# A change to a kernel

A Trainium2 kernel in Tile. Each change is traced through the code before it is run; then its result is given, and at the end why.

## The kernel

This version passes the check below. Parts that the changes do not touch are left out, as marked.

~~~python
import math
from contextlib import ExitStack
import concourse.bass as bass
import concourse.tile as tile
from concourse import mybir
from concourse.bass import ts
from concourse.masks import make_identity
from concourse._compat import with_exitstack
FP = mybir.dt.float32
I32 = mybir.dt.int32
AF = mybir.ActivationFunctionType
ALU = mybir.AluOpType
AX = mybir.AxisListType
PSUM = bass.MemoryType.PSUM
P = 128
EPS = 1e-5
L2_EPS = 1e-12
HEADS = 16
# ... lines 19 to 37 left out
):
    nc = tc.nc
    B, N, D = x.shape
    DC = D // P
    T = B * N
    NT = T // P
# ... lines 44 to 46 left out
    QB = 512
    QT = QB // P
    NBLK = T // QB
    NJ = N // P
    PAIR = 2
    E = router.shape[1]
    I2 = w1.shape[2]
    I = I2 // 2
    FC = E * I // P
    IR = I - P
    TOP = 2
    SETS = ((0, (NBLK - 1) * QT), ((NBLK - 1) * QT, NT))
    FULL = -((E * (P - 1) - TOP * SETS[0][1] * P) // P)
    ONES = TOP * SETS[0][1] + E
    ALL = (TOP * NT * P + E * (P - 1)) // P
    PARTS = 3
    xt = x.rearrange("b (t p) d -> p (b t) d", p=P)
    ot = out.rearrange("b (t p) d -> p (b t) d", p=P)
    const = ctx.enter_context(tc.tile_pool(name="const", bufs=1))
    keep = ctx.enter_context(tc.tile_pool(name="keep", bufs=1))
    xs = keep.tile([P, NT, D], FP, name="xs")
    WEIGHT, TO, BATCH, ROW = D, D + 1, D + 2, D + 4
    rows = keep.tile([P, NT, ROW], FP, name="rows")
    hT = rows[:, :, :D].rearrange("p t (c q) -> p t c q", q=P)
    chosen = keep.tile([P, NT, TOP, E], FP, name="chosen")
    share = keep.tile([P, NT], FP, name="share")
    place = keep.tile([P, NT, TOP], FP, name="place")
    place_i = keep.tile([P, NT, TOP], I32, name="place_i")
    second_to = keep.tile([P, NT], I32, name="second_to")
    at_w1 = keep.tile([P, ALL], I32, name="at_w1")
    at_w2 = keep.tile([P, ALL], I32, name="at_w2")
    wkv_sb = const.tile([P, DC, 2 * DH], FP, name="wkv_sb")
    wq_sb = const.tile([P, DC, HID], FP, tag="wq", name="wq_sb")
    wout_sb = const.tile([P, HEADS, D], FP, name="wout_sb")
    rt_sb = const.tile([P, DC, E], FP, name="rt_sb")
    cT_sb = const.tile([P, DC, B], FP, name="cT_sb")
    gn_col = const.tile([P, DC], FP, name="gn_col")
# ... lines 84 to 88 left out
    for t in range(QT):
        nc.sync.dma_start(out=xs[:, t, :], in_=xt[:, t, :])
# ... lines 91 to 93 left out
    for t in range(QT, TPB):
        nc.sync.dma_start(out=xs[:, t, :], in_=xt[:, t, :])
    nc.sync.dma_start(out=wq_sb[:, :, QB:], in_=wq_in[:, :, QB:])
    nc.sync.dma_start(out=wmod_sb[:, :, 2 * D :], in_=wmod_in[:, :, 2 * D :])
    nc.sync.dma_start(out=xs[:, TPB:, :], in_=xt[:, TPB:, :])
    nc.sync.dma_start(out=wout_sb, in_=wout.rearrange("(h p) n -> p h n", p=P))
    nc.sync.dma_start(out=rt_sb, in_=router.rearrange("(c p) e -> p c e", p=P))
    ident = const.tile([P, P], FP, name="ident")
    make_identity(nc, ident)
    ones = const.tile([P, P], FP, name="ones")
    nc.vector.memset(ones, 1.0)
    before = const.tile([P, P], FP, name="before")
    nc.gpsimd.affine_select(
# ... lines 107 to 117 stand in the diff
    gb = const.tile([P, B, D], FP, name="gb")
    one_cb = const.tile([P, D], FP, name="one_cb")
    sb = const.tile([P, D], FP, name="sb")
    latest = {}
    def rsqrt(out, src, scale, add):
        nc.gpsimd.tensor_scalar(out, src, scale, add, ALU.mult, ALU.add)
        latest["pool"] = nc.gpsimd.tensor_tensor(
            out, out, minus_half[:, : out.shape[1]], ALU.pow
        ).ins
    def statistics(pool, rows, n, name):
        mv = pool.tile([P, QT, 2], FP, tag="mv", name=f"mv_{name}")[:, :n, :]
        for i, row in enumerate(rows):
            st = pool.tile([P, 6], FP, tag="st", name=f"st_{name}_{i}")
# ... lines 131 to 135 left out
    dram = ctx.enter_context(tc.tile_pool(name="dram", bufs=1, space=bass.MemoryType.DRAM))
    sorted_x = dram.tile([ALL * P, ROW], FP, name="sorted_x")
    results = dram.tile([(TOP * NT + ALL) * P, D], FP, name="results")
    class Scattered:
        def __init__(self, name):
            self.name, self.all = name, []
        def alone(self, ins, reason, keep=()):
            tc.declare_no_dep(ins, group=self.name, keep=keep, reason=reason)
            tc.add_to_no_dep_group(self.name, ins)
        def add(self, ins):
            self.alone(ins.ins, "each writes rows of its own")
            self.all.append(ins.ins)
        def read(self, ins, n):
            assert n <= len(self.all)
            self.alone(ins.ins, "the others write other rows", self.all[:n])
            for s in self.all[:n]:
                tc.add_manual_dep(
                    ins.ins,
                    s.name,
                    mybir.DependencyInfo(mybir.DependencyClass.Sync, mybir.DependencyReason.DATA),
                    reason="reads what they wrote",
# ... lines 157 to 163 stand in the diff
        work = attn.enter_context(tc.tile_pool(name="work", bufs=2))
        small = attn.enter_context(tc.tile_pool(name="small", bufs=4))
        ps_s = attn.enter_context(tc.tile_pool(name="ps_s", bufs=3, space=PSUM))
        ps_o = attn.enter_context(tc.tile_pool(name="ps_o", bufs=2, space=PSUM))
        ps_m = attn.enter_context(tc.tile_pool(name="ps_m", bufs=3, space=PSUM))
        gout_bc = work.tile([P, QT, D], FP, tag="proj", name="gout_bc", bufs=1)[:, 0, :]
        nc.sync.dma_start(out=gout_bc, in_=g_out.partition_broadcast(P))
        sc = small.tile([P, DC, B], FP, tag="sc", name="sc", bufs=1)
        nc.scalar.activation(sc, cT_sb, AF.Silu)
        scb = work.tile([P, DC, B, P], FP, tag="scb", name="scb", bufs=1)
        nc.vector.tensor_copy(scb, sc.unsqueeze(3).to_broadcast([P, DC, B, P]))
        def mod_row(b, lo, n, name):
            ps = ps_m.tile([P, 2 * D], FP, tag="mm", name=f"{name}_{b}")
            for c in range(DC):
                nc.tensor.matmul(
                    ps[:, :n],
# ... lines 180 to 184 left out
            return ps
        def modulate_in(b):
            ps = mod_row(b, 0, 2 * D, "s_c")
            nc.vector.tensor_scalar(one_ca[:, b, :], ps[:, D:], 1.0, None, ALU.add)
            nc.scalar.copy(sa[:, b, :], ps[:, :D])
        def gate(dst, b, lo, name):
            ps = mod_row(b, lo, D, name)
            g = work.tile([P, D], FP, tag="h", name=f"g_{name}{b}")
            nc.vector.tensor_copy(g, ps[:, :D])
            mag = work.tile([P, D], FP, tag="z", name=f"mag_{name}{b}")
            nc.vector.scalar_tensor_tensor(mag, g, -1.0, g, ALU.mult, ALU.max)
            nc.vector.tensor_scalar(mag, mag, 0.25, None, ALU.max)
            nc.vector.tensor_scalar(g, g, 0.0, 2.0, ALU.is_ge, ALU.mult)
            nc.vector.scalar_tensor_tensor(dst, g, -1.0, mag, ALU.add, ALU.mult)
        def gate_a(b):
            gate(gg[:, b, :], b, 2 * D, "ga")
            nc.vector.tensor_tensor(gg[:, b, :], gg[:, b, :], gout_bc, ALU.mult)
        def gate_b(b):
            gate(gb[:, b, :], b, 5 * D, "gb")
        def modulate_moe(b):
            ps = mod_row(b, 3 * D, 2 * D, "s_b")
            nc.vector.tensor_scalar(one_cb, ps[:, D:], 1.0, None, ALU.add)
            nc.scalar.copy(sb, ps[:, :D])
        def tables():
# ... lines 209 to 214 stand in the diff
                nc.vector.tensor_copy(rows[:, :, TO].bitcast(I32), second_to)
                nc.vector.tensor_scalar(second_to, second_to, 1, None, ALU.add)
                for b in range(B):
                    nc.vector.memset(rows[:, b * TPB : (b + 1) * TPB, BATCH:], float(b))
        def clear_sorted():
            zero = work.tile([P, ROW], FP, tag="h", name="zero")
            nc.vector.memset(zero, 0.0)
            by_tile = sorted_x.rearrange("(m p) d -> p m d", p=P)
            nc.sync.dma_start(out=by_tile, in_=zero.unsqueeze(1).to_broadcast([P, ALL, ROW]))
            nobody = work.tile([P, ALL, 1], I32, tag="z", name="nobody")
            nc.gpsimd.iota(nobody, [[P, ALL]], base=TOP * NT * P, channel_multiplier=1)
            with nc.allow_non_contiguous_dma(reason="one number of each row"):
                nc.sync.dma_start(out=by_tile[:, :, TO : TO + 1].bitcast(I32), in_=nobody)
        w1_at = []
        def load_w1():
            w1_sb = keep.tile([P, E, DC, I2], FP, tag="w1", name="w1_sb")
# ... lines 231 to 233 left out
            w1_at.append(w1_sb)
        def load_w2():
            w2s = const.tile([P, E, 2, D], FP, tag="wq", name="w2s")
# ... lines 237 to 240 left out
            w1_at.append(w2s)
        kT = big.tile([P, T], FP, name="kT")
        vs = big.tile([P, NT, DH], FP, name="vs")
        def normalised(src, n, scale, name):
            return scaled(src, n, lengths(src, n, scale, name), name)
        def lengths(src, n, scale, name):
            sq = work.tile([P, n, DH], FP, tag="sq", name=f"sq_{name}", bufs=1)
            rn = small.tile([P, n], FP, tag="rn", name=f"rn_{name}")
            nc.scalar.activation(sq, src, AF.Square)
            nc.vector.tensor_reduce(rn, sq, AX.X, ALU.add)
            rsqrt(rn, rn, 1.0 / ROOT_SCALE**2, L2_EPS / (scale * ROOT_SCALE) ** 2)
            return rn
        def scaled(src, n, rn, name):
            vn = work.tile([P, n, DH], FP, tag=f"vn{n}", name=f"vn_{name}")
            latest["multiplied"] = nc.vector.tensor_tensor(
                vn, src, rn.unsqueeze(2).to_broadcast([P, n, DH]), ALU.mult
            ).ins
            return vn
        z_of, kn_of = {}, {}
        def norm_in(t, h, mv, rs, i):
            b = t // TPB
            nc.vector.scalar_tensor_tensor(
                h, xs[:, t, :], mv[:, i, 0:1], one_ca[:, b, :], ALU.subtract, ALU.mult
            )
            nc.vector.scalar_tensor_tensor(
                h, h, rs[:, i : i + 1], sa[:, b, :], ALU.mult, ALU.add
            )
        def norm_again(t, h, mv, rs, i):
            z = work.tile([P, D], FP, tag="z", name=f"z_{t}")
            nc.vector.tensor_scalar(
                z, h, mv[:, i, 0:1], rs[:, i : i + 1], ALU.subtract, ALU.mult
            )
            z_of[t] = z
        def transposed(t, both):
            z = z_of.pop(t)
# ... lines 276 to 278 left out
            for c in range(DC):
                if both and c:
                    nc.vector.tensor_scalar(
                        hT[:, t, c, :], tp[:, c, :], gn_col[:, c : c + 1], None, ALU.mult
# ... lines 283 to 300 left out
        def key_lengths(tiles, kvs):
            rn = small.tile([P, QT], FP, tag="rn", name=f"rnk_{tiles[0]}")[:, : len(tiles)]
            for i, kv in enumerate(kvs):
                sq = work.tile([P, HG, DH], FP, tag="sq", name=f"sqk_{tiles[i]}", bufs=1)
# ... lines 305 to 307 left out
        def normalised_keys(tiles, kvs, rn):
            for i, kv in enumerate(kvs):
                kn = work.tile([P, DH], FP, tag="vn1", name=f"vnk_{tiles[i]}")
                nc.vector.tensor_scalar(kn, kv[:, 0, :], rn[:, i : i + 1], None, ALU.mult)
                kn_of[tiles[i]] = kn
        def prep_norm(t):
            mv, rs = statistics(small, [xs[:, t, :]], 1, f"p{t}")
# ... lines 315 to 323 left out
        def prep_key(t):
            kp = ps_m.tile([P, P], FP, tag="mm", name=f"kp_{t}")
            nc.tensor.transpose(kp, kn_of.pop(t), ident)
            nc.scalar.copy(kT[:, ts(t, P)], kp)
        HG = QB // DH
        NG = HEADS // HG
        CW = P // HG
        class Queries:
# ... lines 332 to 336 left out
            def make(self, pool=ps_m, tag="mm"):
                g, i = self.units.pop(0)
# ... lines 339 to 348 left out
            def turn(self, only_act=False):
                g, i, qn = self.made.pop(0)
                tp = ps_m.tile([P, HG, P], FP, tag="mm", name=f"qp_{self.blk}_{i}_{g}")
                for j in range(HG):
                    nc.tensor.transpose(tp[:, j, :], qn[:, j, :], ident)
                if i == 0:
                    self.group(g)
                dst = self.groups[g][:, :, ts(i, P)]
                if i % 2 and not only_act:
                    nc.vector.tensor_copy(dst, tp)
                else:
                    nc.scalar.copy(dst, tp)
# ... lines 361 to 366 left out
        def attention(blk, q, steps, besides):
            b = blk * QB // N
            sums, outs, probs = {}, {}, {}
# ... lines 370 to 378 left out
            def gather(h, j):
                p = probs.pop((h, j))
                if j == 0:
                    outs[h] = ps_o.tile([P, QB], FP, tag="o", name=f"o_{blk}_{h}")
                    sums[h] = work.tile(
# ... lines 384 to 389 left out
                if j:
                    first = probs.pop(h) if j == 1 else sums[h]
# ... lines 392 to 394 left out
            def close(h0):
# ... lines 396 to 408 left out
                for i in range(HG):
                    wide = work.tile(
                        [P, QB], FP, tag="wide", name=f"wide_{blk}_{h0 + i}", bufs=HG
                    )
                    nc.sync.dma_start(out=wide, in_=spread[i, :].partition_broadcast(P))
                    nc.vector.tensor_tensor(
                        q.head(h0 + i), q.head(h0 + i), wide, ALU.mult
# ... lines 416 to 419 left out
            for n, (h, j) in enumerate(steps):
                for f in besides.pop(n, ()):
# ... lines 422 to 427 left out
            assert not besides
            return lambda: close(HEADS - HG)
        def project(blk, q, last, o, between):
            def done(i, g):
                for f in between.get((i, g), ()):
                    f()
            def heads(ps, i, lo, hi):
                for h in range(lo, hi):
                    nc.tensor.matmul(
                        ps,
# ... lines 438 to 442 left out
            first = HEADS - HG
            ps = [ps_m.tile([P, D], FP, tag="mm", name=f"pr_{blk}_{i}") for i in range(2)]
            heads(ps[0], 0, 0, 3)
            last()
            heads(ps[0], 0, 3, first)
            heads(ps[1], 1, 0, first)
            for i in range(2):
                heads(ps[i], i, first, HEADS)
                nc.scalar.copy(o[:, i, :], ps[i])
                done(i, NG - 1)
            for i in range(2, QT):
                ps = ps_m.tile([P, D], FP, tag="mm", name=f"pr_{blk}_{i}")
                for g in range(NG):
                    heads(ps, i, g * HG, (g + 1) * HG)
                    if g == NG - 1:
                        nc.scalar.copy(o[:, i, :], ps)
                    done(i, g)
        class Settle:
            def __init__(self, blk):
                self.blk = blk
                self.o = work.tile([P, QT, D], FP, tag="proj", name=f"proj_{blk}", bufs=1)
                self.of_o, self.of_x, self.rT = [None] * QT, [None] * QT, [None] * QT
                self.ls = keep.tile([P, QT, E], FP, tag="ls", name=f"ls_{blk}")
# ... lines 466 to 468 left out
            def moments(self, rows, i0, name):
                n = len(rows)
                mv, rs = statistics(self.small, rows, n, f"{name}{self.blk}_{i0}")
# ... lines 472 to 474 left out
            def residual(self, i0, i1):
                blk, o = self.blk, self.o
                b = blk * QB // N
                t0 = blk * QT
                for i in range(i0, i1):
                    nc.vector.tensor_scalar(
                        o[:, i, :], o[:, i, :], *self.of_o[i], ALU.subtract, ALU.mult
                    )
                    nc.vector.tensor_tensor(o[:, i, :], o[:, i, :], gg[:, b, :], ALU.mult)
                at = xs[:, t0 + i0 : t0 + i1, :]
                nc.vector.tensor_tensor(at, at, o[:, i0:i1, :], ALU.add)
            def norms(self, i0, i1):
                t0 = self.blk * QT
                self.of_x[i0:i1] = self.moments([xs[:, t0 + i, :] for i in range(i0, i1)], i0, "x")
# ... lines 489 to 492 left out
            def turn(self, i):
                t = self.blk * QT + i
                row = rows[:, t, :D]
                mean, rs = self.of_x[i]
                nc.vector.scalar_tensor_tensor(
                    row, xs[:, t, :], mean, one_cb, ALU.subtract, ALU.mult
                )
                nc.vector.scalar_tensor_tensor(row, row, rs, sb, ALU.mult, ALU.add)
                tp = self.psum.tile([P, DC, P], FP, tag=self.tag, name=f"tp2_{t}")
                for c in range(DC):
                    nc.tensor.transpose(tp[:, c, :], row[:, ts(c, P)], ident)
                self.rT[i] = self.wide.tile([P, DC, P], FP, tag="h", name=f"rT_{t}")
                nc.scalar.copy(self.rT[i], tp)
            def logits(self, i):
                rT = self.rT[i]
                lg = self.psum.tile([P, E], FP, tag=self.tag, name=f"lg_{self.blk}_{i}")
                for c in range(DC):
                    nc.tensor.matmul(
                        lg, rT[:, c, :], rt_sb[:, c, :], start=(c == 0), stop=(c == DC - 1)
                    )
                nc.vector.tensor_copy(self.ls[:, i, :], lg)
            def weights(self):
                blk, ls = self.blk, self.ls
                t0 = blk * QT
                def wide(a):
                    return a.unsqueeze(2).to_broadcast([P, QT, E])
                def largest(k):
                    m = self.small.tile([P, QT], FP, tag="m", name=f"m_{blk}_{k}")
                    at = chosen[:, t0 : t0 + QT, k, :]
                    nc.vector.tensor_reduce(m, ls, AX.X, ALU.max)
                    nc.vector.tensor_tensor(at, ls, wide(m), ALU.is_equal)
                    nc.vector.tensor_tensor(
                        at, at, rank.unsqueeze(1).to_broadcast([P, QT, E]), ALU.mult
                    )
                    r = self.small.tile([P, QT], FP, tag="r", name=f"r_{blk}_{k}")
                    nc.vector.tensor_reduce(r, at, AX.X, ALU.max)
                    nc.vector.tensor_tensor(at, at, wide(r), ALU.is_equal)
                    return m, at
# ... lines 531 to 536 stand in the diff
                nc.vector.tensor_scalar(p1, e2, 1.0, None, ALU.add)
                nc.vector.reciprocal(p1, p1)
                nc.vector.tensor_tensor(e2, e2, p1, ALU.mult)
        filled = keep.tile([P, E], FP, name="filled")
        nc.vector.memset(filled, 0.0)
        full = keep.tile([P, E], FP, name="full")
        end = keep.tile([P, PARTS, E], FP, name="end")
        limit = keep.tile([P, E], FP, name="limit")
        below = keep.tile([P, E], FP, name="below")
        above = keep.tile([P, E], FP, name="above")
        def count(blk, work, psum, tag):
            t0 = blk * QT
            n = QT * TOP
            pairs = chosen[:, t0 : t0 + QT].rearrange("p t k e -> p (t k) e")
            ps = psum.tile([P, 2, n, E], FP, tag=tag, name=f"count_{blk}")
            for i, m in enumerate((before, ones)):
                nc.tensor.matmul(
                    ps[:, i].rearrange("p n e -> p (n e)"),
                    m,
                    pairs.rearrange("p n e -> p (n e)"),
# ... lines 557 to 586 stand in the diff
            pairs = chosen[:, t0:t1].rearrange("p t k e -> p (t k) e")
            number = place[:, t0:t1].rearrange("p t k -> p (t k)")
            def of_expert(table, name):
                each = work.tile([P, n, E], FP, tag="h", name=f"each_{name}_{i}")
                nc.vector.tensor_tensor(
                    each, pairs, table.unsqueeze(1).to_broadcast([P, n, E]), ALU.mult
                )
# ... lines 594 to 608 stand in the diff
            nc.vector.tensor_tensor(
                past,
                counts[:, m0:m1].unsqueeze(2).to_broadcast([P, n, k]),
                end[:, :parts].rearrange("p a e -> p (a e)").unsqueeze(1).to_broadcast([P, n, k]),
                ALU.is_ge,
            )
            owner = work.tile([P, n], FP, tag="z", name=f"owner_{m0}")
            nc.vector.tensor_reduce(owner, past, AX.X, ALU.add)
            nc.vector.tensor_scalar(owner, owner, float(k - 1), None, ALU.min)
            part = work.tile([P, n], FP, tag="h", name=f"part_{m0}")
            for a in range(1, parts):
                nc.vector.tensor_scalar(
                    part, owner, float(E), -float(E), ALU.is_ge, ALU.mult
                )
# ... lines 623 to 633 stand in the diff
            nc.vector.tensor_tensor(
                end[:, 1], end[:, 1], end[:, 0, E - 1 : E].to_broadcast([P, E]), ALU.add
            )
            nc.vector.tensor_scalar(limit, full, float(P), None, ALU.mult)
            nc.vector.tensor_tensor(below, end[:, 0], full, ALU.subtract)
# ... lines 639 to 665 stand in the diff
                out_offset=bass.IndirectOffsetOnAxis(ap=to, axis=0),
                in_=rows[:, t, :],
                in_offset=None,
            )
            into_x.add(ins)
        def scatter_some(k, t, n):
            to = work.tile([P, HG, DH], I32, tag="sq", name=f"to_{k}_{t}", bufs=1)[:, 0, :n]
            nc.vector.tensor_copy(to, place_i[:, t : t + n, k])
            for i in range(n):
                scatter(to[:, i : i + 1], t + i)
        def choose_second(t0, t1):
            nc.gpsimd.tensor_copy(rows[:, t0:t1, WEIGHT], share[:, t0:t1])
            nc.gpsimd.tensor_copy(rows[:, t0:t1, TO].bitcast(I32), second_to[:, t0:t1])
        def warm(n, name):
            ps = ps_m.tile([P, QB], FP, tag="mm", name=f"warm_{name}")
            for _ in range(n):
                nc.tensor.matmul(
                    ps.rearrange("p (a b) -> p a b", b=P),
                    ones,
                    ones.unsqueeze(1).to_broadcast([P, QB // P, P]),
# ... lines 686 to 690 left out
        def some_queries(tiles, h0):
            u = ps_s.tile([P, PAIR, PAIR, DH], FP, tag="s", name=f"q_{tiles[0]}_{h0}")
            for i, t in enumerate(tiles):
                for c in range(DC):
                    nc.tensor.matmul(
                        u[:, i].rearrange("p h d -> p (h d)"),
                        hT[:, t, c, :],
                        wq_sb[:, c, h0 * DH : (h0 + PAIR) * DH],
# ... lines 699 to 702 left out
        def turn_some(tiles, h0, vn):
            tp = ps_m.tile([P, PAIR, PAIR, P], FP, tag="mm", name=f"qp_{tiles[0]}_{h0}")
            for h in range(PAIR):
                for i in range(PAIR):
                    nc.tensor.transpose(tp[:, h, i, :], vn[:, i * PAIR + h, :], ident)
            dst = q.groups[0][:, h0 : h0 + PAIR, tiles[0] * P : (tiles[0] + PAIR) * P]
            nc.scalar.copy(dst.rearrange("p h (i k) -> p h i k", k=P), tp)
        low, high = [list(range(t, t + PAIR)) for t in range(0, QT, PAIR)]
        def first_norm(tiles, mv, rs):
            both = work.tile([P, QB], FP, tag="p", name=f"h_{tiles[0]}", bufs=4)
            hs = [both[:, ts(i, D)] for i in range(PAIR)]
            for i, t in enumerate(tiles):
                norm_in(t, hs[i], mv, rs, i)
            return hs
        def second_norm(tiles, hs, mv, rs):
            for i, t in enumerate(tiles):
                norm_again(t, hs[i], mv, rs, i)
        middle, last = [list(range(t, t + PAIR)) for t in range(QT, TPB, PAIR)]
# ... lines 721 to 726 left out
        with tc.manual_schedule(engines=engines):
            warm(3, "a")
            x_low = statistics(small, [xs[:, t, :] for t in low], PAIR, "p_low")
            x_high = statistics(small, [xs[:, t, :] for t in high], PAIR, "p_high")
            modulate_in(0)
            none = small.tile([P, 1], FP, name="none", bufs=1)
            nc.scalar.activation(none, ones[:, 0:1], AF.Exp)
            warm(7, "b")
            h_low = first_norm(low, *x_low)
            n_low = statistics(small, h_low, PAIR, "n_low")
            h_high = first_norm(high, *x_high)
            second_norm(low, h_low, *n_low)
            n_high = statistics(small, h_high, PAIR, "n_high")
# ... lines 740 to 746 left out
            x_mid = statistics(small, [xs[:, t, :] for t in middle], PAIR, "p_mid")
# ... lines 748 to 759 left out
            both = work.tile([P, QB], FP, tag="p", name="h_mid", bufs=4)
            h_mid = [both[:, ts(i, D)] for i in range(PAIR)]
# ... lines 762 to 766 left out
            q_more = some_queries(low, PAIR)
            n_mid = statistics(small, h_mid, PAIR, "n_mid")
# ... lines 769 to 777 left out
        def norms_of_last():
            with tc.issue_after(anchor):
                x_last = statistics(small, [xs[:, t, :] for t in last], PAIR, "p_last")
                h_last = []
                for i, t in enumerate(last):
                    h = work.tile([P, D], FP, tag="h", name=f"h_{t}")
                    norm_in(t, h, *x_last, i)
                    h_last.append(h)
                n_last = statistics(small, h_last, PAIR, "n_last")
                second_norm(last, h_last, *n_last)
        def on_tensor(f, *a):
            with tc.issue_after(latest["tensor"]):
                f(*a)
        def turn_rows(tiles):
            for t in tiles:
                transposed(t, False)
        def keys_of(tiles):
            kvs = [key_value(t, ps_m, "mm") for t in tiles]
            for t, kv in zip(tiles, kvs):
                value(t, kv)
            normalised_keys(tiles, kvs, key_lengths(tiles, kvs))
        def turn_keys(tiles):
            for t in tiles:
                prep_key(t)
        def finish_low():
            turn_some(low, PAIR, normalised(q_more, HG, SCALE, "q_more"))
        def make_rest():
            made["rest"] = normalised(some_queries(high, PAIR), HG, SCALE, "q_rest")
        def turn_rest():
            turn_some(high, PAIR, made["rest"])
        FIRST = ((0, NJ // 2), (NJ // 2, NJ // 2 + PAIR), (NJ // 2 + PAIR, NJ))
        settle = None
        for blk in range(NBLK):
# ... lines 811 to 816 left out
            def at(h, j, f, *a):
                besides[h * NJ + j].append(lambda: f(*a))
            after = Queries(blk + 1) if blk + 1 < NBLK else None
            for h in range(HEADS):
                src = q if h < HEADS - HG else after
                if src is not None:
                    late = (11, 8, 5, 1)[h] if not blk and h < HG else 0
                    at(h, late, src.make)
                    at(h, late + 4, src.turn)
            if settle is not None:
                for i in range(QT):
# ... lines 828 to 833 stand in the diff
                at(0, 0, on_tensor, turn_rows, middle)
                at(0, 1, on_tensor, keys_of, middle)
                at(0, 3, finish_low)
                at(0, 5, on_tensor, turn_keys, middle)
                at(0, 5, on_tensor, turn_rows, last)
                at(0, 6, on_tensor, keys_of, last)
                at(1, 2, on_tensor, turn_keys, last)
# ... lines 841 to 853 left out
            if blk == NBLK - 1:
                at(QT + 2, 2, place_first, work)
                times = [(k, t) for k in range(TOP) for t in range(0, SETS[0][1], 3)]
                for n, (k, t) in enumerate(times):
                    if k and not t:
                        at(QT + 3 + n, 2, choose_second, *SETS[0])
                    at(QT + 3 + n, 3, scatter_some, k, t, 3)
                at(HEADS - HG + 1, 0, load_w2)
            for t in range(TPB, NT):
# ... lines 863 to 868 left out
            settle = Settle(blk)
            between = {}
            if after is None:
                between = {
                    (1, NG - 1): [lambda: settle.all_norms(0, 2)],
                    (2, NG - 1): [lambda: settle.all_norms(2, 3)],
                    (3, 1): [lambda: settle.turn(0)],
                    (3, 2): [lambda: settle.logits(0), lambda: settle.turn(1)],
                    (3, 3): [lambda: settle.logits(1)],
                }
            project(blk, q, last, settle.o, between)
            if after is not None:
                settle.all_norms(0, QT)
            q = after
        w1_sb, w2s = w1_at
    with ExitStack() as moe:
        NEXT = 5
        me = moe.enter_context(tc.tile_pool(name="me", bufs=1))
        mg = moe.enter_context(tc.tile_pool(name="mg", bufs=3))
# ... lines 888 to 894 stand in the diff
        TURNS = 3
        acts = [mg.tile([P, 2 * P], FP, name=f"sact_{i}", bufs=1) for i in range(TURNS)]
        for a in acts:
            nc.gpsimd.memset(a[:, I:], 0.0)
        w1_flat = w1_sb.rearrange("p e c i -> p (e c i)")
        w2_flat = w2s.rearrange("p e c d -> p (e c d)")
        last = (E - 1) * DC * I2
# ... lines 902 to 904 left out
        class Sorted:
            def __init__(self, m):
                self.m = m
                if m < EARLY + NEXT:
                    pool = mx if m < EARLY else me
# ... lines 910 to 913 left out
                into_x.read(load, TOP * (SETS[0][1] if m < FULL else NT))
            def turn(self):
                m = self.m
                tp = ps_t.tile([P, DC, P], FP, tag="t", name=f"xp_{m}")
                for c in range(DC):
                    nc.tensor.transpose(tp[:, c, :], self.x[:, ts(c, P)], ident)
                self.xT = mg.tile([P, DC, P], FP, tag="xT", name=f"xT_{m}")
                nc.scalar.copy(self.xT, tp)
            def up(self):
                m = self.m
                at = nc.values_load(
# ... lines 925 to 928 left out
                    skip_runtime_bounds_check_because="the expert's number is clamped",
# ... lines 930 to 939 left out
                g = mg.tile([P, I], FP, tag="g", name=f"sg_{m}")
                nc.scalar.activation(g, u[:, :I], AF.Silu)
                self.act = acts[m % TURNS]
                nc.vector.tensor_tensor(self.act[:, :I], g, u[:, I:], ALU.mult)
            def turn_back(self):
                m = self.m
                tp = ps_t.tile([P, 2, P], FP, tag="t", name=f"ap_{m}")
                for c in range(2):
                    nc.tensor.transpose(tp[:, c, :], self.act[:, ts(c, P)], ident)
                self.actT = mg.tile([P, 2, P], FP, tag="sactT", name=f"sactT_{m}")
                nc.scalar.copy(self.actT, tp)
            def down(self):
                m = self.m
                at = nc.values_load(
                    at_w2[0:1, m : m + 1],
                    engines=[mybir.EngineType.PE],
                    min_val=0,
                    max_val=(E - 1) * 2 * D,
                    skip_runtime_bounds_check_because="the expert's number is clamped",
                )
                y = ps_y.tile([P, D], FP, tag="y", name=f"sy_{m}")
                for c in range(2):
                    nc.tensor.matmul(
                        y,
                        self.actT[:, c, :],
                        w2_flat[:, c * D :][:, bass.ds(at, D)],
                        start=(c == 0),
                        stop=(c == 1),
                    )
                ysb = mg.tile([P, D], FP, tag="ysb", name=f"ysb_{m}", bufs=5)
                self.evicted = nc.vector.scalar_tensor_tensor(
                    ysb, y, self.x[:, WEIGHT : WEIGHT + 1], self.gate, ALU.mult, ALU.mult
                )
                ins = nc.gpsimd.indirect_dma_start(
                    out=results,
                    out_offset=bass.IndirectOffsetOnAxis(
                        ap=self.x[:, TO : TO + 1].bitcast(I32), axis=0
                    ),
                    in_=ysb,
                    in_offset=None,
                )
                self.scattered = ins.ins
                into_results.add(ins)
            def gates(self):
                if self.m >= ONES:
                    self.gate = gb[:, B - 1, :]
                    return
                self.gate = mg.tile([P, D], FP, tag="gate", name=f"gate_{self.m}")
                nc.vector.scalar_tensor_tensor(
                    self.gate, gb_more, self.x[:, BATCH : BATCH + 1], gb[:, 0, :],
                    ALU.mult, ALU.add,
                )
        def fetch(t):
            y = row_buffer(f"y_{t}").rearrange("p (k d) -> p k d", k=TOP)
            load = nc.sync.dma_start(
                out=y,
                in_=results[TOP * t * P : TOP * (t + 1) * P, :].rearrange(
                    "(p k) d -> p k d", k=TOP
                ),
# ... lines 999 to 1025 stand in the diff
            for f in late.get(m, ()):
                f()
            if m < ALL:
# ... lines 1029 to 1059 stand in the diff
    import concourse.bacc as bacc
    from concourse.bass_utils import run_bass_kernel_spmd
    w2 = np.asarray(inputs["L0_ffn_w2"])
    laid = [
        ("x", inputs["L0_attn_x"]),
        ("g_norm", inputs["L0_attn_g_norm"]),
        ("wq", inputs["L0_attn_Wq"]),
        ("wkv", inputs["L0_attn_Wkv"]),
# ... lines 1068 to 1077 left out
    for name, a in laid:
        a = np.ascontiguousarray(a)
        arrays[f"in_{name}_dram"] = a
        args.append(
# ... lines 1082 to 1086 left out
    args.append(
# ... lines 1088 to 1095 left out
~~~

## The check

Each version is built for the chip and then run in the instruction-level simulator with its race detector on. The run must end, and the outputs must be finite and agree with the reference within bounds. A version can fail by a data race, a semaphore race, a deadlock, NaN or inf, wrong values, a read of memory that it has not written, or a refusal by the build. The simulator fills memory that was never written with NaN and refuses most reads of bytes that still belong to an earlier tile. Tile gives a tile its slot at its first write; tiles of one tag take their slots in the order in which the code first writes them, while other ready work may be reordered; a deadlock over slots is found when the kernel is built. The race detector takes semaphore waits and drains, with what follows from them, as order. Queue order serves between TensorE's matmuls and transposes, except in the row-tile case below; on another engine it does not order a compute instruction's write after an earlier compute instruction's read, whatever the distance. It also counts as data races, when nothing orders them, two engines on one PSUM bank and 32-partition quadrant, reads included; two matmuls from different row tiles of one tiling mode into one bank and quadrant; and two Pool instructions in which different Q7 cores both read or both write the same 16 partitions, the cores being counted from each operand's start partition. A wait on an engine's compute instruction covers its earlier compute instructions. Most reads of SBUF or PSUM bytes last written under another tensor's name are refused, padding included.

## Change 1, to the kernel above

~~~diff
--- before.py
+++ after.py
@@ -107,11 +107,17 @@
         before, ones, [[1, P]], ALU.is_gt, 0.0, base=0, channel_multiplier=-1
     )
     counts = const.tile([P, ALL], FP, name="counts")
+    in_rows = const.tile([P, NT], FP, name="in_rows")
     minus_half = const.tile([P, QT], FP, name="minus_half")
     nc.vector.memset(minus_half, -0.5)
     euler = const.tile([P, QT], FP, name="euler")
     nc.vector.memset(euler, math.e)
     rank = const.tile([P, E], FP, name="rank")
+    upto = const.tile([P, E, E], FP, name="upto")
+    nc.gpsimd.affine_select(
+        upto, ones[:, : E * E].rearrange("p (e f) -> p e f", f=E), [[1, E], [-1, E]], ALU.is_ge, 0.0,
+        base=0, channel_multiplier=0,
+    )
     one_ca = const.tile([P, B, D], FP, name="one_ca")
     sa = const.tile([P, B, D], FP, name="sa")
     gg = const.tile([P, B, D], FP, name="gg")
@@ -157,7 +163,7 @@
                 )
     into_x = Scattered("into_x")
     into_results = Scattered("into_results")
-    EARLY = 3
+    EARLY = 2
     mx = ctx.enter_context(tc.tile_pool(name="mx", bufs=1))
     with ExitStack() as attn:
         big = attn.enter_context(tc.tile_pool(name="big", bufs=1))
@@ -209,6 +215,7 @@
             with tc.issue_after(latest["pool"]), tc.issue_after(latest["vector"]):
                 nc.gpsimd.iota(at_w1, [[1, ALL]], base=0, channel_multiplier=0)
                 nc.vector.tensor_copy(counts, at_w1)
+                nc.vector.tensor_scalar(in_rows, counts[:, :NT], float(P), None, ALU.mult)
                 for e in range(E):
                     nc.vector.memset(rank[:, e : e + 1], float(E - e))
                 nc.gpsimd.iota(second_to, [[TOP * P, NT]], base=0, channel_multiplier=TOP)
@@ -531,6 +538,9 @@
                 m1, at1 = largest(0)
                 nc.vector.scalar_tensor_tensor(ls, at1, FAR, ls, ALU.mult, ALU.add)
                 m2, at2 = largest(1)
+                self.largest = m1, m2
+            def shares(self):
+                t0, (m1, m2) = self.blk * QT, self.largest
                 p1, e2 = rows[:, t0 : t0 + QT, WEIGHT], share[:, t0 : t0 + QT]
                 nc.vector.tensor_tensor(e2, m2, m1, ALU.subtract)
                 nc.gpsimd.tensor_tensor(e2, euler, e2, ALU.pow)
@@ -557,30 +567,37 @@
                     start=True,
                     stop=True,
                 )
+            sums = [
+                work.tile([P, n + 1, E], FP, tag="runs", name=f"runs_{blk}_{i}") for i in range(2)
+            ]
+            nc.vector.tensor_copy(sums[0][:, 0], filled)
+            nc.vector.tensor_copy(sums[0][:, 1:], ps[:, 1])
+            by = 1
+            while by <= n:
+                old, new = sums
+                nc.vector.tensor_tensor(new[:, by:], old[:, by:], old[:, : n + 1 - by], ALU.add)
+                nc.vector.tensor_copy(new[:, :by], old[:, :by])
+                sums, by = [new, old], 2 * by
             own = work.tile([P, n, E], FP, tag="z", name=f"own_{blk}")
-            for i in range(n):
-                nc.vector.tensor_tensor(own[:, i], ps[:, 0, i], filled, ALU.add)
-                nc.vector.tensor_tensor(filled, filled, ps[:, 1, i], ALU.add)
+            nc.vector.tensor_tensor(own, ps[:, 0], sums[0][:, :n], ALU.add)
+            nc.vector.tensor_copy(filled, sums[0][:, n])
             nc.vector.tensor_tensor(own, own, pairs, ALU.mult)
             nc.vector.tensor_reduce(
                 place[:, t0 : t0 + QT].rearrange("p t k -> p (t k)"), own, AX.X, ALU.add
             )
         def tiles_of(out, work, op, first, n):
             over = work.tile([P, E, n], FP, tag="z", name=f"over_{first}")
-            nc.vector.tensor_scalar(
-                over, counts[:, first : first + n].unsqueeze(1).to_broadcast([P, E, n]),
-                float(P), None, ALU.mult,
-            )
             nc.vector.tensor_tensor(
-                over, filled.unsqueeze(2).to_broadcast([P, E, n]), over, op
+                over,
+                filled.unsqueeze(2).to_broadcast([P, E, n]),
+                in_rows[:, first : first + n].unsqueeze(1).to_broadcast([P, E, n]),
+                op,
             )
             nc.vector.tensor_reduce(out, over, AX.X, ALU.add)
-        def summed(end, n):
-            nc.vector.tensor_copy(end[:, 0:1], n[:, 0:1])
-            for e in range(1, E):
-                nc.vector.tensor_tensor(
-                    end[:, e : e + 1], end[:, e - 1 : e], n[:, e : e + 1], ALU.add
-                )
+        def summed(end, n, work, name):
+            part = work.tile([P, E, E], FP, tag="z", name=f"part_{name}")
+            nc.vector.tensor_tensor(part, upto, n.unsqueeze(1).to_broadcast([P, E, E]), ALU.mult)
+            nc.vector.tensor_reduce(end, part, AX.X, ALU.add)
         def places(i, work):
             t0, t1 = SETS[i]
             n = (t1 - t0) * TOP
@@ -594,15 +611,15 @@
                 out = work.tile([P, n], FP, tag="z", name=f"{name}_{i}")
                 nc.vector.tensor_reduce(out, each, AX.X, ALU.add)
                 return out
-            beyond = of_expert(limit, "limit")
-            nc.vector.tensor_tensor(beyond, number, beyond, ALU.is_ge)
+            beyond = work.tile([P, n], FP, tag="beyond", name=f"beyond_{i}", bufs=1)
+            nc.vector.tensor_tensor(beyond, number, of_expert(limit, "limit"), ALU.is_ge)
+            first = of_expert(below, "below")
+            nc.vector.tensor_tensor(first, first, number, ALU.add)
             more = of_expert(above, "above")
             nc.vector.tensor_tensor(beyond, beyond, more, ALU.mult)
-            nc.vector.tensor_tensor(number, number, beyond, ALU.add)
-            first = of_expert(below, "below")
-            nc.vector.tensor_tensor(
-                place_i[:, t0:t1].rearrange("p t k -> p (t k)"), number, first, ALU.add
-            )
+            return nc.vector.tensor_tensor(
+                place_i[:, t0:t1].rearrange("p t k -> p (t k)"), first, beyond, ALU.add
+            ).ins
         def experts(m0, m1, parts, work, tag):
             n, k = m1 - m0, parts * E
             past = work.tile([P, n, k], FP, tag=tag, name=f"past_{m0}")
@@ -623,11 +640,9 @@
                 nc.vector.tensor_tensor(owner, owner, part, ALU.add)
             nc.vector.tensor_scalar(at_w1[:, m0:m1], owner, float(DC * I2), None, ALU.mult)
             nc.vector.tensor_scalar(at_w2[:, m0:m1], owner, float(2 * D), None, ALU.mult)
-        def in_rows(table):
-            nc.vector.tensor_scalar(table, table, float(P), None, ALU.mult)
         def place_first(work):
             tiles_of(full, work, ALU.is_ge, 1, SETS[0][1])
-            summed(end[:, 0], full)
+            summed(end[:, 0], full, work, "full")
             nc.vector.tensor_scalar(
                 end[:, 1], rank, -1.0, float(E + 1), ALU.mult, ALU.add
             )
@@ -639,27 +654,30 @@
             nc.vector.tensor_scalar(above, end[:, 1], -1.0, None, ALU.add)
             nc.vector.tensor_tensor(above, above, end[:, 0], ALU.subtract)
             for table in (below, above):
-                in_rows(table)
+                nc.vector.tensor_scalar(table, table, float(P), None, ALU.mult)
             places(0, work)
             experts(0, FULL, 1, work, "h")
+        def limits_of_second():
+            nc.vector.tensor_scalar(full, full, 1.0, None, ALU.add)
+            nc.vector.tensor_scalar(limit, full, float(P), None, ALU.mult)
+            nc.vector.tensor_tensor(below, end[:, 1], full, ALU.subtract)
+            nc.vector.tensor_scalar(below, below, float(P), None, ALU.mult)
         def place_second(work):
             more = end[:, 2]
-            tiles_of(limit, work, ALU.is_gt, 0, NT)
-            nc.vector.tensor_scalar(full, full, 1.0, None, ALU.add)
-            nc.vector.tensor_tensor(limit, limit, full, ALU.subtract)
-            nc.vector.tensor_scalar(limit, limit, 0.0, None, ALU.max)
-            summed(more, limit)
+            needs = work.tile([P, E], FP, tag="needs", name="needs")
+            tiles_of(needs, work, ALU.is_gt, 0, NT)
+            nc.vector.tensor_tensor(needs, needs, full, ALU.subtract)
+            nc.vector.tensor_scalar(needs, needs, 0.0, None, ALU.max)
+            summed(more, needs, work, "more")
             nc.vector.tensor_tensor(
                 more, more, end[:, 1, E - 1 : E].to_broadcast([P, E]), ALU.add
             )
-            nc.vector.tensor_tensor(below, end[:, 1], full, ALU.subtract)
-            nc.vector.tensor_tensor(above, more, limit, ALU.subtract)
+            nc.vector.tensor_tensor(above, more, needs, ALU.subtract)
             nc.vector.tensor_tensor(above, above, end[:, 1], ALU.subtract)
-            nc.vector.tensor_scalar(limit, full, float(P), None, ALU.mult)
-            for table in (below, above):
-                in_rows(table)
-            places(1, work)
-            experts(FULL, ALL, PARTS, work, "past")
+            nc.vector.tensor_scalar(above, above, float(P), None, ALU.mult)
+            placed = places(1, work)
+            with tc.issue_after(placed):
+                experts(FULL, ALL, PARTS, work, "past")
         def scatter(to, t):
             ins = nc.gpsimd.indirect_dma_start(
                 out=sorted_x,
@@ -828,6 +846,7 @@
                     at(1 + i, 2, settle.turn, i)
                     at(1 + i, 3, settle.logits, i)
                 at(1 + QT, 2, settle.weights)
+                at(1 + QT, 2, settle.shares)
                 at(1 + QT, 4, count, blk - 1, work, ps_m, "mm")
             if blk == 0:
                 at(0, 0, norms_of_last)
@@ -888,7 +907,6 @@
         ms = moe.enter_context(tc.tile_pool(name="ms", bufs=2))
         RING = 18
         mr = moe.enter_context(tc.tile_pool(name="mr", bufs=RING))
-        my = moe.enter_context(tc.tile_pool(name="my", bufs=4))
         ps_u = moe.enter_context(tc.tile_pool(name="ps_u", bufs=3, space=PSUM))
         ps_t = moe.enter_context(tc.tile_pool(name="ps_t", bufs=3, space=PSUM))
         ps_y = moe.enter_context(tc.tile_pool(name="ps_y", bufs=2, space=PSUM))
@@ -999,27 +1017,30 @@
             )
             into_results.read(load, ONES if t < SETS[0][1] else ALL)
             return y
-        def combine(t, y):
-            res = my.tile([P, D], FP, tag="res", name=f"res_{t}")
-            nc.vector.tensor_tensor(res, y[:, 0, :], y[:, 1, :], ALU.add)
-            nc.vector.tensor_tensor(res, res, xs[:, t, :], ALU.add)
-            nc.sync.dma_start(out=ot[:, t, :], in_=res)
+        def combine(t, y, queue):
+            sum_ = y[:, 0, :]
+            nc.vector.tensor_tensor(sum_, sum_, y[:, 1, :], ALU.add)
+            nc.vector.tensor_tensor(sum_, sum_, xs[:, t, :], ALU.add)
+            queue.dma_start(out=ot[:, t, :], in_=sum_)
         settle.pools(mg, ms, ps_t, "t")
         gb_more = mg.tile([P, D], FP, name="gb_more", bufs=1)
         nc.vector.tensor_tensor(gb_more, gb[:, 1, :], gb[:, 0, :], ALU.subtract)
         tiles = []
         fetched, have = [], 0
-        LAG = 4
+        back = done = 0
         late = {
             0: [lambda: settle.all_norms(QT - 1, QT)],
             1: [lambda: settle.turn(QT - 2)],
             2: [lambda: settle.logits(QT - 2)],
-            5: [lambda: settle.turn(QT - 1)],
-            6: [lambda: settle.logits(QT - 1), settle.weights],
-            8: [lambda: count(NBLK - 1, mg, ps_t, "t"), lambda: place_second(mg)],
+            3: [limits_of_second],
+            4: [lambda: settle.turn(QT - 1)],
+            5: [lambda: settle.logits(QT - 1), settle.weights],
+            6: [settle.shares],
+            7: [lambda: count(NBLK - 1, mg, ps_t, "t"), lambda: place_second(mg)],
         }
-        SCATTERS = 9
-        for m in range(ALL + LAG):
+        SCATTERS = 8
+        LATER = 24
+        for m in range(ALL + 3):
             there = ALL if m >= SCATTERS + TOP else FULL
             while len(tiles) < min(m + 1 + PRE, there):
                 tiles.append(Sorted(len(tiles)))
@@ -1029,31 +1050,31 @@
                 tiles[m].turn()
             if 0 <= m - 1 < ALL:
                 tiles[m - 1].up()
-            if 0 <= m - 3 < ALL:
-                tiles[m - 3].gates()
-                tiles[m - 3].turn_back()
-            if m >= LAG:
-                tiles[m - LAG].down()
+            sooner = m >= LATER
+            while back < min(m - 2 + sooner, ALL):
+                tiles[back].gates()
+                tiles[back].turn_back()
+                back += 1
+            while done < min(m - 3 + sooner, ALL):
+                tiles[done].down()
+                done += 1
             if SCATTERS <= m < SCATTERS + TOP:
                 k = m - SCATTERS
-                with tc.issue_after(tiles[m - LAG].scattered):
+                with tc.issue_after(tiles[done - 1].scattered):
                     if k:
                         choose_second(*SETS[1])
                     for t in range(*SETS[1]):
                         scatter(place_i[:, t, k : k + 1], t)
-            n = (m - (ONES + LAG - 1)) * 2
-            for t in range(have, max(have, min(n, SETS[0][1]))):
-                fetched.append((m, t, fetch(t)))
+            for t in range(have, min(max(have, 2 * (done - ONES)), SETS[0][1])):
+                fetched.append((t, fetch(t)))
                 have = t + 1
-            while fetched and fetched[0][0] <= m - 2:
-                with tc.issue_after(tiles[m - LAG].evicted.ins):
-                    combine(*fetched.pop(0)[1:])
-        assert have == SETS[0][1]
-        for _, t, y in fetched:
-            combine(t, y)
-        fetched = [(t, fetch(t)) for t in range(*SETS[1])]
-        for t, y in fetched:
-            combine(t, y)
+        assert have == SETS[0][1] and done == ALL
+        for i, (t, y) in enumerate(fetched):
+            behind = tiles[min(ALL - 3 + i // 2, ALL - 1)].evicted.ins
+            with tc.issue_after(behind):
+                combine(t, y, nc.sync if i < PAIR * 2 else nc.scalar)
+        for t, y in [(t, fetch(t)) for t in range(*SETS[1])]:
+            combine(t, y, nc.sync)
 _OUT = ((2, 1024, 256), "float32")
 def kernel(**inputs):
     import numpy as np
~~~

### Trace

1. Hunks in order.
- New const tiles `in_rows` [P,NT] and `upto` [P,E,E]; `upto` comes from `affine_select` on `ones[:, :E*E]`.
- `EARLY` 3 to 2: tile 2 leaves `mx`.
- `tables` writes `in_rows`.
- `weights` is split; `shares` holds `m1, m2` (tag "m") longer.
- `count`: scan in two tiles of the new tag "runs".
- `tiles_of` reads `in_rows`; `summed` takes a tag "z" tile.
- `places`: new tag "beyond" (bufs=1), new order of tag "z" tiles.
- `limits_of_second`, tag "needs"; `experts` is issued after `placed`.
- `settle.shares` is added at step (1+QT, 2).
- Pool `my` goes; `combine` works in place in `y`.
- `late`, `SCATTERS`, `LATER`, `back`/`done` counters; every `combine` moves behind the loop.

2. Sizes. `_OUT` gives B=2, N=1024, D=256, so NT=16, QT=4, NBLK=4, SETS=((0,12),(12,16)). E is not printed. With E=8: FULL = -((1016-3072)//128) = 17, ONES = 32, ALL = (4096+1016)//128 = 39. That fits `LATER = 24` lying inside the loop. E*E = 64 fits the 128 columns of `ones`.

3. Is `upto` the right triangle? `before` uses `[[1, P]]` with multiplier -1, a value of column minus partition under `is_gt`. For `upto` the value is e − f under `is_ge`, so it holds 1 where f ≤ e. `part[e,f] = upto[e,f]*n[f]`, reduced over X, is the inclusive sum the old loop gave. Both Pool operands start at partition 0 in SBUF.

4. Is `in_rows` written before it is read? `tables` writes it from `counts[:, :NT]`, which needs NT=16 ≤ ALL=39. Its call is left out, but the old `tiles_of` read `counts` from the same function. Reads are `[1:13]` and `[0:16]`, both inside 16 columns. The comparison `filled op 128*count` keeps its operand order.

5. The scan, n=8, nine entries. `sums[0]` = [filled, c0..c7]. Trip by=1 writes `new[1:]` = old[1:]+old[:8] and `new[:1]`. Trips by=2, 4, 8 follow; by=8 gives `new[8:]` = old[8:]+old[:1]. Every trip writes all nine entries. After the swap `sums[0]` is the newest, entry i being filled + c0..c(i−1), which is what `own[:, i]` added before. Entry 8 goes to `filled`. Two tiles are live under "runs": `work` has bufs=2 and `mg` has 3. Only VectorE reads `ps`, with one PSUM input per instruction.

6. Do the "z" tiles of `places` fit two slots in `work`? First-write order is limit, below, above. The limit tile is released after `beyond = number is_ge limit`. `first` stays live to the last add. `more` takes the limit tile's slot, whose only reader was issued earlier. At most two are live, which is why `beyond` has its own tag. `beyond_1` comes from `mg`, a separate pool. The value is below + number + beyond·above, as before. `number` is no longer updated, and no printed line reads that slice of `place` afterwards.

7. Does `limits_of_second` at m=3 clobber live tables? It rewrites `full`, `limit`, `below`, all `keep` tiles last read in `place_first` inside the attention scope; Tile orders the writes behind those reads. Old `below` = (end1 − (full+1))·128 and old `limit` = (full+1)·128 match. `needs` subtracts the already incremented `full`, as the old code did, and replaces `limit` in `summed` and in `above`. `needs` is written by the reduce in `tiles_of` before its first read.

8. Tag "m" across the split. In attention `shares` follows `weights` in the same list entry. In the expert phase `ms` has bufs=2; `m1, m2` fill both from m=5 to m=6, and `largest` is the only printed user of tag "m". `shares` at m=6 writes `rows[..., WEIGHT]` and `share` before the scatter at m=8 and `choose_second` at m=9. `turn(3)` at m=4 precedes `logits(3)` at m=5.

9. Scatter timing. `late[7]` writes `place_i[:, 12:16]`; scatters are traced at m=8 and m=9. `there` becomes ALL at m=10, after both, so `into_x.read(load, 32)` finds 24+8 entries. Until then tiles stop at 17, above every m used. At m=8 `done` = 5, so `tiles[4].scattered` exists.

10. The pipeline jump. At m=23: back=21, done=20. At m=24: `up(23)` is traced first, then `back` runs to 23 (tiles 21, 22) and `done` to 22 (tiles 20, 21). `acts[23 % 3]` = acts[2] was last read by `turn_back(20)` at m=23. From m=25, `up(24)` writes acts[0] after `turn_back(21)`. Tags "gate" and "sactT" have three slots: at m=24 tiles 20, 21, 22 are live, exactly three, and tile 22 takes the slot of tile 19, released by `down(19)` at m=23. At the last trip m=41, done = min(39, 39) = 39.

11. Fetch counts. `2*(done-ONES)`: done=33 at m=35 fetches t=0,1; done=38 at m=40 reaches 12, so the assert holds. `into_results.read(load, 32)` needs 32 scatters traced and has at least 33.

12. Can the ring starve now that twelve `y` tiles wait for the end? `row_buffer` and `PRE` are left out; RING=18 suggests that tiles from EARLY+NEXT=7 upward and the `y` tiles share `mr`. On that reading, live counts are: m=35, tiles 33..38 plus 2 = 8; m=40, tile 38 plus 12 = 13; after the loop 12+4 = 16. All stay at or below 18. Should slots rotate strictly, `y_0` takes the slot 18 allocations back, that of a tile near 21, long released. The last four fetches would reuse slots of tiles near 33 to 36, released by their `down`.

13. Can `issue_after(behind)` close a cycle? Combines 0,1 go behind `evicted` of tile 36, 2,3 behind 37, the rest behind 38. Those evictions need only tile loads and PE work, none of which waits on a `combine`. On the sync queue the stores of `y_0..3` wait on the eviction of tiles 36 and 37, whose loads were traced earlier. The `nc.scalar` stores wait on tile 38's eviction, after its last ScalarE copy. The Trainium skill, "DMA: Bandwidth & Descriptors", states that plain DMAs from ACT use HWDGE as those from SP do, so the queue is legal.

14. In-place `combine`: `sum_` is `y[:, 0, :]` of the same tile, read and written at the same addresses. The store reads it under Tile's tracking, and the slot's release depends on that store. Each store writes its own `ot[:, t, :]`.

15. Space. `const` gains 64 + 256 bytes. `work` gains 2×288 bytes for "runs" and 96 for "beyond". `mx` loses a row tile of 1040 bytes, which covers it in the attention phase. In the expert phase `my` frees 4096 bytes. The full total cannot be formed from the printed lines.

16. Weighing. No printed line yields a fault. The unprinted `row_buffer`, `PRE` and the attention-phase space remain open, with a slot deadlock or a refusal as the possible outcomes. The riskiest new access is twelve `y` tiles held in the ring while the last tiles run; `RING = 18` against a peak of 16 closes it. The version should pass.

Verdict before the run: it passes the check (chance of passing: 77 in 100).

### Result

The version passed the check.

## Why change 1 passed

A near version deadlocked:

~~~text
DeadlockException: Deadlock detected!
Tile w2s_6014 (needed by I-6015, InstMemset from kernel.py::245) is waiting for a slot of tag 'wq' of pool 'const' (bufs=1); all of that tag's slots are held by wq_sb_71.
Tile above_0_5463 (needed by I-5464, InstTensorReduce from kernel.py::612) is waiting for a slot of tag 'z' of pool 'work' (bufs=2); all of that tag's slots are held by below_0_5458, limit_0_5453.
If the tiles on a line above must be live at the same time, raise bufs= for their tag or give some of them another tag.
  line 1113, in kernel: with tile.TileContext(nc) as tc:
~~~

From that version to this one:

~~~diff
--- before.py
+++ after.py
@@ -612,6 +612,6 @@
                 nc.vector.tensor_reduce(out, each, AX.X, ALU.add)
                 return out
-            beyond = of_expert(limit, "limit")
-            nc.vector.tensor_tensor(beyond, number, beyond, ALU.is_ge)
+            beyond = work.tile([P, n], FP, tag="beyond", name=f"beyond_{i}", bufs=1)
+            nc.vector.tensor_tensor(beyond, number, of_expert(limit, "limit"), ALU.is_ge)
             first = of_expert(below, "below")
             nc.vector.tensor_tensor(first, first, number, ALU.add)
@@ -1039,5 +1039,5 @@
             7: [lambda: count(NBLK - 1, mg, ps_t, "t"), lambda: place_second(mg)],
         }
-        SCATTERS = 10
+        SCATTERS = 8
         LATER = 24
         for m in range(ALL + 3):
~~~

The tightest place is the order of tag "z" tiles in `places(0, work)`, where `work` has bufs=2. The change moves `first = of_expert(below, "below")` ahead of `more = of_expert(above, "above")` and keeps `first` live to the final add into `place_i`.

In the near version `beyond = of_expert(limit, "limit")` made the limit tile the long-lived result. `limit_0` and `below_0` held both slots. `above_0` needed a third, while `limit_0` could only be released after `beyond * more`, which reads `above_0`. The message names this cycle: `above_0_5463` waits on tag 'z', held by `below_0_5458, limit_0_5453`. The `w2s` line is likely a consequence, since `wq_sb` is released only once the stalled attention work finishes. The build gave no program.

This version adds `beyond = work.tile([P, n], FP, tag="beyond", ..., bufs=1)`. The limit tile then has one reader, the `is_ge` that writes `beyond`, and frees its slot before `above_0` is written. At most two "z" tiles of `places` are live. The other line that differs, `SCATTERS`, is used only in the expert-phase loop and does not touch the tiles of `places(0, work)`.

The original kernel used the blamed line safely: its order was limit, above, below, and the add of `beyond` into `number` released the limit tile before `below` was made.

The rule comes from the message and the code: tiles of one tag that must be live together cannot outnumber that tag's bufs.

On a chip. No chip run of this version is shown, and a pass in the simulator leaves that open.

The trace in hindsight. Step 6 decided it: it counted limit, below, above against two slots and named the "beyond" tag as the reason they fit. Step 13 is false in one sentence: the evictions need more than tile loads and PE work, among other things the ScalarE copies into `xT` and `actT`, the `Silu` and the VectorE multiply in `up`. None of these waits on a `combine`, so its conclusion stands. Step 2 guessed E=8; FULL=17, ONES=32 and ALL=39 follow from that guess, and steps 4 and 9 to 13 use them, while the byte counts 256 and 288 of step 15 use E=8 itself. Step 4 rested on the left-out call of `tables`, step 8 on printed users of tag "m" only, step 12 on the unprinted `row_buffer` and `PRE`, and step 15 formed no total. The pass settles those doubts for the build and the simulator: the ring did not starve, the space sufficed, and `in_rows` was written before its reads.

To carry over. When a change reorders the calls of a helper that allocates under one tag, list each returned tile's last reader and count the tiles live at each first write against that tag's bufs. A tile updated in place as a running result holds its slot until the last use of that result.
